# A change to a kernel

A Trainium2 kernel in raw Bass. Each change is traced through the code before it is run; then its result is given, and at the end why.

## The inputs

The reference program's inputs, by name, type and shape:

~~~text
L0_attn_x: float32 [16, 256, 128]
L0_attn_W_qkv: float32 [3072, 128]
L0_attn_b_qkv: float32 [3072]
L0_attn_W_o: float32 [128, 1024]
L0_attn_b_o: float32 [128]
L0_ffn_w_gate: int32 [384, 128]
L0_ffn_w_up: int32 [384, 128]
L0_ffn_w_down: int32 [128, 384]
L1_attn_W_qkv: float32 [128, 384]
L1_attn_b_qkv: float32 [384]
L1_attn_W_out: float32 [128, 128]
L1_attn_b_out: float32 [128]
L1_ffn_w_gate: int32 [384, 128]
L1_ffn_w_up: int32 [384, 128]
L1_ffn_w_down: int32 [128, 384]
L2_attn_Wq: float32 [128, 128]
L2_attn_Wk: float32 [128, 128]
L2_attn_Wv: float32 [128, 128]
L2_ffn_router_w: float32 [128, 4]
L2_ffn_router_b: float32 [4]
L2_ffn_wq: float32 [4, 128, 128]
L2_ffn_bq: float32 [4, 128]
L2_ffn_wk: float32 [4, 128, 128]
L2_ffn_bk: float32 [4, 128]
L2_ffn_wv: float32 [4, 128, 128]
L2_ffn_bv: float32 [4, 128]
L2_ffn_wo: float32 [4, 128, 128]
L2_ffn_bo: float32 [4, 128]
L3_attn_qkv_w: float32 [128, 384]
L3_attn_qkv_b: float32 [384]
L3_attn_out_w: float32 [128, 128]
L3_attn_out_b: float32 [128]
L3_ffn_k0: bool [256, 512]
L3_ffn_k1: bool [512, 512]
L3_ffn_k2: bool [512, 128]
L3_ffn_s0: float32 []
L3_ffn_s1: float32 []
L3_ffn_s2: float32 []
~~~

## The kernel

This version passes the check below. Parts that the changes do not touch are left out, as marked.

~~~python
from contextlib import ExitStack
import numpy as np
import concourse.bass as bass
from concourse import mybir
F32 = mybir.dt.float32
BF16 = mybir.dt.bfloat16
I32 = mybir.dt.int32
U8 = mybir.dt.uint8
ALU = mybir.AluOpType
ACT = mybir.ActivationFunctionType
AX_X = mybir.AxisListType.X
P = 128
D = 128
BATCHES = 16
SEQ = 256
# ... lines 16 to 18 left out
HEADS = 16
HD = 8
SLOT = 32
# ... lines 22 to 27 left out
EXPERTS = 4
# ... lines 29 to 32 left out
FREQS = D // 2 + 1
# ... lines 34 to 37 left out
class Plan:
    def __init__(self, jobs, weights, unroll, first, rounds, drain, misc_uses=()):
        self.jobs, self.weights, self.unroll, self.first = jobs, weights, unroll, first
        self.rounds, self.drain, self.misc_uses = rounds, drain, misc_uses
class Weights:
    def __init__(self, wq=None, wk=None, wv=None, wo=None, bq=None, bk=None, bqk=None, bv=None, bo=None, bo_parts=None, wq2=None, wk2=None,
                 rot_bias=None, tables=None, router=None, router_b=None, exp_scale=1.0, ones_value=1.0,
                 gate=None, up=None, down=None, kqv=None, back=None, k0=None, k1=None, k2=None, s=None):
        self.wq, self.wk, self.wv, self.wo, self.bq, self.bk, self.bqk, self.bv, self.bo = wq, wk, wv, wo, bq, bk, bqk, bv, bo
        self.bo_parts, self.wq2, self.wk2, self.rot_bias, self.tables = bo_parts, wq2, wk2, rot_bias, tables
# ... lines 48 to 53 left out
def stage(nc, ctx, name):
    held = []
    def sem(n):
        held.append(ctx.enter_context(nc.semaphore(f"{name}_{n}")))
        return held[-1]
    def sb(n, shape, dt=F32):
        return ctx.enter_context(nc.sbuf_tensor(f"{name}_{n}", shape, dt))
# ... lines 61 to 84 left out
def layer_norm(nc, m, name, rms=False, add_to_x=False, first=False, meanwhile=None):
    with ExitStack() as ctx:
        sem, sb, begin = stage(nc, ctx, name)
# ... lines 88 to 94 left out
        xn_ready, turned_ready, xT_written, x_added = sem("xn_ready"), sem("turned_ready"), sem("xT_written"), sem("x_added")
# ... lines 96 to 99 left out
        def _(dve):
# ... lines 101 to 117 left out
            dve.tensor_tensor(tmp, dif, dif, ALU.mult).then_inc(dve_step, 1)
            n[0] = 3
            then_wait(dve.tensor_tensor(var, stats[:, :, 2], stats[:, :, 5], ALU.add))
            then_wait(dve.scalar_tensor_tensor(out=var, in0=tmp, scalar=float(D // 4), in1=var, op0=ALU.mult, op1=ALU.add))
            if rms:
                then_wait(dve.tensor_scalar(guarded, var, (1.0 + RMS_EPS) / D, RMS_EPS * LN_EPS, ALU.mult, ALU.add))
            else:
                then_wait(dve.tensor_scalar(guarded, var, 1.0 / D, LN_EPS, ALU.mult, ALU.add))
            dve.tensor_scalar(mean, mean, 0.5, None, ALU.mult).then_inc(guarded_ready, 1)
            dve.wait_ge(guarded_ready, 1)
            dve.wait_ge(root_ready, 1)
            then_wait(dve.reciprocal(rstd, root))
            then_wait(dve.tensor_tensor(tmp, rstd, rstd, ALU.mult))
            then_wait(dve.tensor_tensor(tmp, tmp, guarded, ALU.mult))
            then_wait(dve.tensor_scalar(tmp, tmp, -0.5, 1.5, ALU.mult, ALU.add))
            then_wait(dve.tensor_tensor(rstd, rstd, tmp, ALU.mult))
            def group(b, turns):
                g = b if turns is None else turns * 2 + (b + 2)
                if turns is not None:
                    dve.wait_ge(turned_ready, turns * 2 + (b + 1))
                    if add_to_x:
                        dve.wait_ge(x_added, turns * 2 + (b + 1))
                for k in range(4):
                    last = dve.tensor_scalar(xn[:, b, k, :], m.x4[:, g, k, :], by_group(mean)[:, g, k:k + 1], by_group(rstd)[:, g, k:k + 1],
                                             ALU.subtract, ALU.mult)
# ... lines 143 to 148 left out
        def _(act):
            act.wait_ge(dve_step, 6)
            act.activation(root, guarded, ACT.Sqrt).then_inc(root_ready, 1)
            with act.Fori(0, GROUPS // 2) as r:
                for b in range(2):
                    act.wait_ge(turned_ready, r * 2 + (b + 1))
                    act.activation(m.xT8[:, r * 2 + b, :], turned[b][:, :], ACT.Copy).then_inc(xT_written, 1)
        @block.tensor
        def _(pe):
            def group(b, turns):
# ... lines 159 to 163 left out
                t.then_inc(turned_ready, 1)
            in_pairs(pe, group)
class Step:
    def __init__(self, plan, at, turns):
        self.plan, self.at = plan, at
        self.turns = turns
        self.past = turns * plan.unroll if turns is not None else 0
    def has(self, off):
        return 0 <= self.at + off < self.plan.jobs
    def known(self, off, least=0):
        return self.at + off >= least
    def n(self, off, per=1, plus=0):
        return self.past * per + ((self.at + off) * per + plus)
    def parity(self, off):
        return (self.at + off) % 2
    def quarter(self, off):
        return (self.at + off) % 4
    def expert(self, off):
        return (self.at + off) % self.plan.weights
    def batch(self, off):
        b = (self.at + off) // self.plan.weights
        return b if self.turns is None else self.turns * (self.plan.unroll // self.plan.weights) + b
    def use(self, kind, off):
        uses = self.plan.misc_uses
        kinds = [k for k, _ in uses]
        mine = kinds.index(kind)
        step = self.at + off - uses[mine][1]
        n = sum(0 <= at + o < self.plan.jobs for at in range(-LEAD, step) for _, o in uses)
        n += sum(0 <= step + o < self.plan.jobs for _, o in uses[:mine + 1])
        past = self.turns * (self.plan.unroll * len(uses) // 2) if self.turns is not None else 0
        return (n - 1) % 2, past + (n + 1) // 2
def wait_alone(engine, sem, value, passed):
    engine.wait_ge(sem, value)
    engine.sem_inc(passed, 1)
def pipeline(engine, plan, step):
    for at in range(-LEAD, plan.first):
        step(Step(plan, at, None))
    with engine.Fori(0, plan.rounds) as turns:
        for u in range(plan.unroll):
            step(Step(plan, plan.first + u, turns))
    for at in range(plan.first + plan.rounds * plan.unroll, plan.jobs + plan.drain):
        step(Step(plan, at, None))
# ... lines 206 to 212 stand in the diff
        projections = 2 if rotary else 1
        raw = sb("raw", [P, projections, 2, SEQ])
        turned = sb("turned", [P, 2, SEQ]) if rotary else None
        rest = sb("rest", [P, 2, SEQ])
        parts = sb("parts", [P, 2, 3, SEQ], BF16)
        stackq, stackk, values = m.stackq, m.stackk, m.values
        probs = sb("probs", [P, HEADS, 2 * SEQ])
        rowmax = sb("rowmax", [P, 2, HEADS, 2])
        maxdif = sb("maxdif", [P, 2, HEADS])
        negmax = sb("negmax", [P, 2, 2, 2, PAIRS], BF16)
        negmaxT = sb("negmaxT", [2 * HEADS, SEQ], BF16)
        oT = sb("oT", [P, 2, SEQ])
        rden = sb("rden", [P, 2, 2, 8])
        y = sb("y", [P, 2, D])
        yT = sb("yT", [P, SEQ])
        psS = [ctx.enter_context(nc.psum_tensor(f"{name}_psS{k}", [P, 512], F32)) for k in range(2)]
        psT = [ctx.enter_context(nc.psum_tensor(f"{name}_psT{k}", [P, 512], F32)) for k in range(2)]
        psO = [ctx.enter_context(nc.psum_tensor(f"{name}_psO{k}", [P, 512], F32)) for k in range(2)]
        shared = [ctx.enter_context(nc.psum_tensor(f"{name}_shared{k}", [P, 512], F32)) for k in range(2)]
        scratch = nc.dram_tensor(f"{name}_scratch", (2, 2, 6, P, SEQ), BF16, kind="Internal").ap()
        stats_done = sem("stats_done")
        ones_set, mask_cleared, tokens_ready = sem("ones_set"), sem("mask_cleared"), sem("tokens_ready")
# ... lines 235 to 241 stand in the diff
        negmax_step, negmax_ready = sem("negmax_step"), sem("negmax_ready")
        maxrow_ready = sem("maxrow_ready")
        shifted_ready, exp_done = sem("shifted_ready"), sem("exp_done")
        pv_ready, oT_ready, rden_ready = sem("pv_ready"), sem("oT_ready"), sem("rden_ready")
        stack_inc, saved_inc = 16 * (4 + (1 if masked else 0)), 16 * 6
        def place(h):
            return h // 4 % 2, 4 * (h // 8) + h % 4
        def shifted_head(u):
            return (-1, u + 4) if u < 12 else (0, u - 12)
        def wait_taken(engine, s, kind, off):
            bank, count = s.use(kind, off)
            engine.wait_ge(misc_taken[bank], count)
        def wait_taken_alone(engine, s, kind, off, passed):
            bank, count = s.use(kind, off)
            wait_alone(engine, misc_taken[bank], count, passed)
        def wait_full(engine, s, kind, off):
            bank, count = s.use(kind, off)
            engine.wait_ge(misc_full[bank], count)
            return shared[bank], misc_taken[bank]
        block = begin()
        @block.sync
        def _(sp):
# ... lines 264 to 266 left out
            def max_rows(s):
# ... lines 268 to 270 left out
                for g in range(2):
                    r = GROUP_ROWS * g + MAX_ROW
                    sp.dma_start(stackq[r:r + 2, s.quarter(0), :, :], negmaxT[HEADS * g:HEADS * (g + 1), :]).then_inc(maxrow_ready, 16)
            def save(s):
# ... lines 275 to 277 left out
                to = scratch[s.parity(3)].rearrange("qk product p t -> qk p product t")
                for part, at, products in ((0, 0, 3), (1, 3, 2), (2, 5, 1)):
                    sp.dma_start(to[0, :, at:at + products, :], parts[:, 0, 0:products, :]).then_inc(parts_saved, 16)
                    sp.dma_start(to[1, :, at:at + products, :], parts[:, 1, part:part + 1, :].to_broadcast([P, products, SEQ])).then_inc(parts_saved, 16)
            def stacks(s):
                b = s.quarter(2)
# ... lines 284 to 286 left out
                if s.known(2, 4):
                    wait_alone(sp, shifted_ready, s.n(-2, HEADS, HEADS), sp_passed)
                src = scratch[s.parity(2)].rearrange("qk product (g d h) t -> qk g product d (h t)", g=2, h=PAIRS)
                for g in range(2):
                    rows = slice(GROUP_ROWS * g, GROUP_ROWS * g + MASK_ROW)
                    sp.dma_start(stackq[rows, b, :, :], src[0, g, :, :, :]).then_inc(stack_ready, 16)
                    sp.dma_start(stackk[rows, b, :, :], src[1, g, :, :, :]).then_inc(stack_ready, 16)
                if masked:
                    row = m.mask_dram[s.batch(2), s.expert(2)]
                    sp.dma_start(stackk[MASK_ROW:P:GROUP_ROWS, b, :, :],
                                 row.unsqueeze(0).unsqueeze(0).to_broadcast([2, PAIRS, SEQ])).then_inc(stack_ready, 16)
# ... lines 298 to 300 left out
                if s.has(0):
                    max_rows(s)
                if s.has(3):
                    save(s)
            pipeline(sp, plan, step)
        @block.tensor
        def _(pe):
            pe.wait_ge(ones_set, 1)
            if clear_mask:
                pe.wait_ge(mask_cleared, 32)
            def fill(s, kind, off):
                bank, count = s.use(kind, off)
# ... lines 313 to 324 stand in the diff
                    mm = pe.matmul(ps[:, t * D:(t + 1) * D], xcur[:, s.quarter(0), t * P:(t + 1) * P],
                                   w.wv[:, s.expert(0), :], start=True, stop=True)
                mm.then_inc(full, 1)
            def scores_part(s, u, t):
                i, pr = place(u)
                r, b = GROUP_ROWS * i, s.quarter(1)
                return pe.matmul(psS[u % 2][:, t * SEQ:(t + 1) * SEQ], stackq[r:r + MAX_ROW, b, pr, t * P:(t + 1) * P],
                                 stackk[r:r + MAX_ROW, b, pr, :], start=True, stop=True, tile_position=(r, 0))
            def shifted_part(s, u, t):
                off, h = shifted_head(u)
                i, pr = place(h)
                r, b = GROUP_ROWS * i, s.quarter(off)
                return pe.matmul(psT[u % 2][:, t * SEQ:(t + 1) * SEQ], stackk[r:r + ZERO_ROW, b, pr, t * P:(t + 1) * P],
                                 stackq[r:r + ZERO_ROW, b, pr, :], start=True, stop=True, tile_position=(r, 0))
            def score_pair(s, u):
                off, h = shifted_head(u)
                if s.has(1):
                    if u == 0:
                        pe.wait_ge(stack_ready, s.n(1, stack_inc, stack_inc))
                    if s.known(1, 1) or u >= 2:
                        pe.wait_ge(max_done, s.n(1, HEADS, u - 1))
                if s.has(off):
                    if h == 0:
                        pe.wait_ge(maxrow_ready, s.n(0, 32, 32))
                    if s.known(off, 1) or h >= 2:
                        pe.wait_ge(exp_done, s.n(off, HEADS, h - 1))
                for t in range(2):
                    if s.has(1):
                        a = scores_part(s, u, t)
                        if t == 1:
                            a.then_inc(scores_ready, 1)
                    if s.has(off):
# ... lines 357 to 375 stand in the diff
                for t in range(2):
                    for half in range(2):
                        c = (2 * t + half) * P
                        mm = pe.transpose(ps[:, c:c + P], oT[:, half, t * P:(t + 1) * P], m.identity[:, :])
                mm.then_inc(full, 1)
            def turn_max(s):
                pe.wait_ge(negmax_ready, s.n(0, 1, 1))
                ps, full = fill(s, "m", 0)
                for t in range(2):
                    mm = pe.transpose(ps[0:2 * HEADS, 0:P].bitcast(BF16)[:, t * P:(t + 1) * P],
                                      negmax[:, t, :, :, :].rearrange("p g a h -> p (g a h)"), m.identity_bf[:, :])
                mm.then_inc(full, 1)
            def turn_y(s):
                wait_taken(pe, s, "o", -2)
                ps, full = fill(s, "y", -2)
# ... lines 391 to 439 stand in the diff
                    return
                act.wait_ge(shifted_ready, s.n(off, HEADS, h + 1))
                if h % 4 == 0 and s.known(off, 1):
                    act.wait_ge(pv_ready, s.n(off, 4, h // 4 - 3))
                act.activation(probs[:, h, :], psT[u % 2][:, :], ACT.Exp, scale=w.exp_scale).then_inc(exp_done, 1)
            def copy_oT(s, off, half):
                act.wait_ge(pv_ready, s.n(off, 4, 2 * half + 2))
                if s.known(off, 1):
                    wait_taken(act, s, "o", off - 1)
                act.activation(oT[:, half, :], psO[half][:, 0:SEQ], ACT.Copy).then_inc(oT_ready, 1)
            def copy_max(s):
                ps, taken = wait_full(act, s, "m", 0)
                if s.known(0, 1):
                    act.wait_ge(maxrow_ready, s.n(0, 32))
                act.activation(negmaxT[:, :], ps[0:2 * HEADS, 0:P].bitcast(BF16), ACT.Copy).then_inc(taken, 1)
            def copy_yT(s):
                ps, taken = wait_full(act, s, "y", -2)
                if s.known(-2, 1):
                    wait_taken(act, s, "out", -3)
                act.activation(yT[:, :], ps[:, 0:SEQ], ACT.Copy).then_inc(taken, 1)
            def step(s):
# ... lines 461 to 476 stand in the diff
        def _(dve):
            for i in range(2):
                last = dve.memset(values[:, :, :, 8 * i:8 * i + 8, 9 * i + HD:9 * i + HD + 1], w.ones_value)
            last.then_inc(ones_set, 1)
            def maxima(s, u):
                dve.wait_ge(scores_ready, s.n(1, HEADS, u + 1))
                if u == 0 and s.known(1, 2):
                    dve.wait_ge(negmax_ready, s.n(1, 1, -1))
                dve.tensor_reduce(rowmax[:, s.parity(1), u, :], psS[u % 2][:, :].rearrange("p (t k) -> p t k", t=2),
                                  AX_X, ALU.max).then_inc(max_done, 1)
            def write_values(s):
                ps, taken = wait_full(dve, s, "v", 0)
                if s.known(0, 2):
                    dve.wait_ge(pv_ready, s.n(0, 4, -4))
                e = s.expert(0)
                for i in range(2):
                    of = slice(D // 2 * i, D // 2 * (i + 1))
                    put = dve.tensor_tensor(values[:, s.parity(0), :, 8 * i:8 * i + 8, 9 * i:9 * i + HD],
# ... lines 495 to 513 stand in the diff
                if s.known(-2, 1):
                    wait_taken(dve, s, "out", -3)
                b, e = s.batch(-2), s.expert(-2)
                if masked:
                    for t in range(2):
                        u = dve.scalar_tensor_tensor(out=m.x32[:, b, t, :], in0=ps[:, t * D:(t + 1) * D],
                                                     scalar=m.gate[:, b, t, e:e + 1], in1=m.x32[:, b, t, :],
                                                     op0=ALU.mult, op1=ALU.add)
                else:
                    u = dve.tensor_tensor(m.x16[:, b, :], ps[:, 0:SEQ], m.x16[:, b, :], ALU.add)
                u.then_inc(taken, 1)
            def output_stats(s):
                wait_taken(dve, s, "out", -2)
                batch_stats(dve, m, s.batch(-2)).then_inc(stats_done, 1)
            def step(s):
# ... lines 529 to 542 stand in the diff
            def tokens(s):
                if s.known(4, 4):
                    wait_taken_alone(pool, s, "v", 0, pool_passed)
                pool.tensor_copy(xcur[:, s.quarter(4), :], m.xT16[:, s.batch(4), :]).then_inc(tokens_ready, 1)
            def turn(s):
                for which in range(2):
                    wait_taken_alone(pool, s, ("qk", "qk2")[which], 3, pool_passed)
                    pool.tensor_tensor(raw[:, which, :, :], raw[:, which, :, :], w.tables[:, which, :, :], ALU.mult).then_inc(turned_ready, 1)
                wait_alone(pool, turned_ready, s.n(3, 3, 2), pool_passed)
                if s.known(3, 1):
                    wait_alone(pool, rest_ready, s.n(3), pool_passed)
                pool.tensor_tensor(turned[:, :, :], raw[:, 0, :, :], raw[:, 1, :, :], ALU.add).then_inc(turned_ready, 1)
                wait_alone(pool, turned_ready, s.n(3, 3, 3), pool_passed)
            def split(s):
                if rotary:
                    turn(s)
                    whole = turned[:, :, :]
                else:
                    wait_taken_alone(pool, s, "qk", 3, pool_passed)
                    whole = raw[:, 0, :, :]
                if s.known(3, 1):
                    wait_alone(pool, parts_saved, s.n(3, saved_inc), pool_passed)
                pool.tensor_copy(parts[:, :, 0, :], whole).then_inc(high_ready, 1)
                wait_alone(pool, high_ready, s.n(3, 1, 1), pool_passed)
# ... lines 567 to 571 left out
            def split_max(s):
                wait_alone(pool, max_done, s.n(0, HEADS, HEADS), pool_passed)
                if s.known(0, 1):
                    wait_taken_alone(pool, s, "m", -1, pool_passed)
                for i in range(2):
                    mx = rowmax[:, s.parity(0), :, :].rearrange("p (c g j) t -> p g t c j", c=2, g=2)[:, i, :, :, :]
                    high = negmax[:, :, i, 0, :].rearrange("p t (c j) -> p t c j", c=2)
                    last = pool.tensor_scalar(high, mx, -1.0, None, ALU.mult)
# ... lines 580 to 588 left out
                pool.tensor_scalar(negmax[:, :, :, 1, :], maxdif[:, :, :].rearrange("p t (g h) -> p t g h", g=2), -1.0, None, ALU.mult).then_inc(negmax_ready, 1)
# ... lines 590 to 597 left out
def attention64(nc, m, w):
    jobs = BATCHES * L0_PAIRS
    plan = Plan(jobs=jobs, weights=L0_PAIRS, unroll=L0_PAIRS, first=L0_PAIRS + 2,
                           rounds=BATCHES - 2, drain=2)
    with ExitStack() as ctx:
        sem, sb, begin = stage(nc, ctx, "a64")
        xcur = sb("xcur", [P, SEQ])
# ... lines 605 to 608 left out
        probs = sb("probs", [P, 2, 2, 384])
# ... lines 610 to 616 left out
        tokens_ready = sem("tokens_ready")
        qk_projected, q_ready, k_ready = sem("qk_projected"), sem("q_ready"), sem("k_ready")
        v_projected, v_ready, scores_ready, negmax_ready = sem("v_projected"), sem("v_ready"), sem("scores_ready"), sem("negmax_ready")
        exp_done, rsum_ready, vr_ready = sem("exp_done"), sem("rsum_ready"), sem("vr_ready")
        pv_ready, zT_ready, out_done, x_updated = sem("pv_ready"), sem("zT_ready"), sem("out_done"), sem("x_updated")
# ... lines 622 to 628 left out
        def _(pool):
            def step(s):
                if s.has(2) and (s.at + 2) % L0_PAIRS == 0:
                    if s.known(2, 1):
                        wait_alone(pool, v_projected, s.n(2), pool_passed)
                    pool.tensor_copy(xcur[:, :], m.xT16[:, s.batch(2), :]).then_inc(tokens_ready, 1)
                if s.has(-1):
                    wait_alone(pool, rsum_ready, s.n(-1, 1, 1), pool_passed)
                    if s.known(-1, 2):
                        wait_alone(pool, pv_ready, s.n(-1, 1, -1), pool_passed)
                    pool.tensor_tensor(vr[:, s.parity(-1), :, :], v[:, s.parity(-1), :, :],
                                       rsum[:, s.parity(-1), :].unsqueeze(2).to_broadcast([P, 4, L0_HD]), ALU.mult).then_inc(vr_ready, 1)
            pipeline(pool, plan, step)
        @block.tensor
        def _(pe):
            pe.wait_ge(m.l0_loaded, m.l0_loads)
            def scores(s):
# ... lines 646 to 648 left out
                if s.known(0, 2):
                    pe.wait_ge(exp_done, s.n(0, 2, -2))
                for h in range(2):
                    diagonal = psS[a][h][:, :].rearrange("p (t c) -> p t c", t=2)[:, :, 0:P]
                    pe.matmul(diagonal, m.identity_bf[:, :], m.causal[:, :].unsqueeze(1).to_broadcast([P, 2, P]),
                              start=True, stop=False, skip_group_check=True)
                for h in range(2):
                    r = slice(64 * h, 64 * h + 64)
                    pe.matmul(psS[a][h][:, 0:SEQ], kT[r, a, 0:P], qT[r, a, :], start=False, stop=False,
                              tile_position=(64 * h, 0), skip_group_check=True)
                for h in range(2):
                    r = slice(64 * h, 64 * h + 64)
                    pe.matmul(psS[a][h][:, SEQ:384], kT[r, a, P:SEQ], qT[r, a, P:SEQ], start=False, stop=True,
                              tile_position=(64 * h, 0), skip_group_check=True).then_inc(scores_ready, 1)
            def project(s):
                p = s.expert(1)
                if p == 0:
                    pe.wait_ge(tokens_ready, s.batch(1) + 1)
# ... lines 667 to 669 left out
                pe.matmul(psQ[:, 0:SEQ], w.wq[:, p * P:(p + 1) * P], xcur[:, :], start=True, stop=True)
                pe.matmul(psQ[:, SEQ:512], w.wk[:, p * P:(p + 1) * P], xcur[:, :], start=True, stop=True).then_inc(qk_projected, 1)
                if s.known(1, 1):
                    pe.wait_ge(v_ready, s.n(1))
                for t in range(2):
                    mm = pe.matmul(psV[:, t * P:(t + 1) * P], xcur[:, t * P:(t + 1) * P], w.wv[:, p * P:(p + 1) * P], start=True, stop=True)
                mm.then_inc(v_projected, 1)
            def prob_values(s):
                b = s.parity(-1)
                pe.wait_ge(vr_ready, s.n(-1, 1, 1))
                if s.known(-1, 1):
                    pe.wait_ge(zT_ready, s.n(-1))
                for h in range(2):
                    pe.matmul(psZ[64 * h:64 * h + 64, P:SEQ], vr[:, b, 2 * h + 1, :], probs[:, b, h, SEQ:384], start=True, stop=False,
                              tile_position=(0, 64 * h), skip_group_check=True)
                for h in range(2):
                    mm = pe.matmul(psZ[64 * h:64 * h + 64, 0:SEQ], vr[:, b, 2 * h, :], probs[:, b, h, 0:SEQ], start=False, stop=True,
                                   tile_position=(0, 64 * h), skip_group_check=True)
                mm.then_inc(pv_ready, 1)
            def project_out(s):
                p, b = s.expert(-2), s.parity(-2)
                pe.wait_ge(zT_ready, s.n(-2, 1, 1))
                if p == 0 and s.at - 2 >= L0_PAIRS:
                    pe.wait_ge(x_updated, s.batch(-2))
                for t in range(2):
                    mm = pe.matmul(psX[:, t * D:(t + 1) * D], zT[:, b, t * P:(t + 1) * P], w.wo[:, p, :],
                                   start=(p == 0 and t == 0), stop=False, skip_group_check=True)
                mm.then_inc(out_step, 1)
                if p == L0_PAIRS - 1:
                    for t in range(2):
                        mm = pe.matmul(psX[:, t * D:(t + 1) * D], m.ones[:, :], w.bo[:, :], start=False, stop=True, skip_group_check=True)
                    mm.then_inc(out_done, 1)
            def step(s):
# ... lines 703 to 706 left out
                if s.has(-2):
                    project_out(s)
                if s.has(-1):
                    prob_values(s)
            pipeline(pe, plan, step)
        @block.scalar
        def _(act):
            def step(s):
                if s.has(0):
                    a = s.parity(0)
                    for h in range(2):
                        act.wait_ge(negmax_ready, s.n(0, 2, h + 1))
                        if h == 0 and s.known(0, 2):
                            act.wait_ge(pv_ready, s.n(0, 1, -1))
                        act.activation(probs[:, a, h, 0:SEQ], psS[a][h][:, 0:SEQ], ACT.Exp, bias=negmax[:, a, 2 * h:2 * h + 1],
                                       accum_out=sums[:, a, 2 * h:2 * h + 1])
                        act.activation(probs[:, a, h, SEQ:384], psS[a][h][:, SEQ:384], ACT.Exp, bias=negmax[:, a, 2 * h + 1:2 * h + 2],
                                       accum_out=sums[:, a, 2 * h + 1:2 * h + 2]).then_inc(exp_done, 1)
                if s.has(-1):
                    act.wait_ge(pv_ready, s.n(-1, 1, 1))
# ... lines 727 to 731 left out
        def _(dve):
            dve.wait_ge(m.l0_loaded, m.l0_loads)
            def step(s):
                if s.has(0):
                    a = s.parity(0)
                    for h in range(2):
                        dve.wait_ge(scores_ready, s.n(0, 2, h + 1))
                        if s.known(0, 2):
                            dve.wait_ge(exp_done, s.n(0, 2, h - 3))
# ... lines 741 to 747 left out
                if s.has(0):
                    dve.wait_ge(exp_done, s.n(0, 2, 2))
                    if s.known(0, 2):
                        dve.wait_ge(vr_ready, s.n(0, 1, -1))
                    dve.reciprocal(rsum[:, s.parity(0), :], sums[:, s.parity(0), :]).then_inc(rsum_ready, 1)
# ... lines 753 to 773 left out
def swiglu(nc, m, name, w):
    with ExitStack() as ctx:
        sem, sb, begin = stage(nc, ctx, name)
# ... lines 777 to 784 left out
        plan = Plan(jobs=GROUPS, weights=1, unroll=2, first=2, rounds=(GROUPS - 3) // 2, drain=1)
        def bank(s, c):
            return (s.at * HCH + c) % 2
        @block.tensor
        def _(pe):
            def step(s):
                for c in range(HCH):
# ... lines 792 to 797 left out
                    if c == 0 and s.has(-1):
# ... lines 799 to 802 left out
                        for t in range(4):
                            for k in range(HCH):
                                mm = pe.matmul(out[h][:, t * D:(t + 1) * D], hidden[:, h, k, t * P:(t + 1) * P], w.down[:, k, :],
                                               start=(k == 0), stop=(k == HCH - 1))
                        mm.then_inc(out_ready, 1)
# ... lines 808 to 820 left out
        def _(dve):
            def step(s):
                for c in range(HCH):
                    if s.has(0):
# ... lines 825 to 828 left out
                        dve.tensor_tensor(hidden[:, s.parity(0), c, :], silu[:, b, :], up[b][:, :], ALU.mult).then_inc(hidden_ready, 1)
# ... lines 830 to 837 left out
def sign_mlp(nc, m, w):
    CH = FF3 // P
    with ExitStack() as ctx:
        sem, sb, begin = stage(nc, ctx, "mlp")
# ... lines 842 to 852 left out
        plan = Plan(jobs=GROUPS, weights=1, unroll=2, first=2, rounds=(GROUPS - 4) // 2, drain=1)
        @block.tensor
        def _(pe):
            def step(s):
                for c in range(CH):
                    if s.has(1):
# ... lines 859 to 862 left out
                        for part in range(3):
                            mm = pe.matmul(banks0[c % 2][:, :], w.k0[:, c * P:(c + 1) * P], xp[:, s.parity(1), part, :],
                                           start=(part == 0), stop=(part == 2))
                        mm.then_inc(p0, 1)
                    if c == 2 and s.has(-1):
# ... lines 868 to 870 left out
                        for t in range(4):
                            for k in range(CH):
                                mm = pe.matmul(out[s.parity(-1)][:, t * D:(t + 1) * D], h1[:, s.parity(-1), k, t * P:(t + 1) * P], w.k2[:, k, :],
                                               start=(k == 0), stop=(k == CH - 1))
                        mm.then_inc(out_ready, 1)
                    if s.has(0):
# ... lines 877 to 880 left out
                        for k in range(CH):
                            for part in range(3):
                                mm = pe.matmul(banks1[c % 2][:, :], w.k1[:, k, c * P:(c + 1) * P], h0p[s.parity(0)][:, k, part, :],
                                               start=(k == 0 and part == 0), stop=(k == CH - 1 and part == 2))
                        mm.then_inc(p1, 1)
# ... lines 886 to 915 left out
        def _(dve):
            def step(s):
                for c in range(CH):
                    if c == 3 and s.has(-1):
                        g = s.batch(-1)
                        dve.wait_ge(out_ready, s.n(-1, 1, 1))
                        dve.scalar_tensor_tensor(out=m.xg[:, g, :], in0=out[s.parity(-1)][:, :], scalar=w.s[:, 2:3], in1=m.xg[:, g, :],
                                                 op0=ALU.mult, op1=ALU.add).then_inc(x_updated, 1)
# ... lines 924 to 929 left out
                    if s.has(0):
# ... lines 931 to 933 left out
                        dve.tensor_scalar(h1[:, s.parity(0), c, :], banks1[c % 2][:, :], w.s[:, 1:2], 0.0, ALU.mult, ALU.max).then_inc(h1_ready, 1)
# ... lines 935 to 942 left out
def fourier_attention(nc, m, w):
    F2 = 2 * FREQS
    with ExitStack() as ctx:
        sem, sb, begin = stage(nc, ctx, "fft")
        xcur = sb("xcur", [P, 2, SEQ])
# ... lines 948 to 962 left out
        tokens_ready, projected, kqv_ready, dve_step, power_ready, size_ready = (
            sem("tokens_ready"), sem("projected"), sem("kqv_ready"), sem("dve_step"), sem("power_ready"), sem("size_ready"))
# ... lines 965 to 969 left out
        plan = Plan(jobs=BATCHES, weights=1, unroll=2, first=3, rounds=(BATCHES - 6) // 2, drain=0)
# ... lines 971 to 974 left out
        def _(pool):
            def step(s):
                if s.has(3):
                    if s.known(3, 2):
                        wait_alone(pool, projected, s.n(1, 1, 1), pool_passed)
                    pool.tensor_copy(xcur[:, s.parity(3), :], m.xT16[:, s.batch(3), :]).then_inc(tokens_ready, 1)
            pipeline(pool, plan, step)
        @block.tensor
        def _(pe):
            def step(s):
                if s.has(0):
# ... lines 986 to 989 left out
                    for i in range(2):
# ... lines 991 to 993 left out
                        mm = pe.matmul(o[:, P:SEQ], kv[:, a, 1, f], m.upto[:, 0:P], start=False, stop=True, skip_group_check=True)
                    mm.then_inc(total_ready, 1)
                if s.has(2):
# ... lines 997 to 1000 left out
                    for t in range(2):
                        mm = pe.matmul(psP[t][:, 0:3 * F2], xcur[:, c, t * P:(t + 1) * P], w.kqv[:, :], start=True, stop=True)
                    mm.then_inc(projected, 1)
                if s.has(0):
# ... lines 1005 to 1007 left out
                    for t in range(2):
                        for i in range(2):
                            mm = pe.matmul(psX[:, t * D:(t + 1) * D], final[:, i, t * P:(t + 1) * P], w.back[:, i, :], start=(i == 0), stop=(i == 1))
                    mm.then_inc(out_ready, 1)
                if s.has(1):
# ... lines 1013 to 1016 left out
                    for i in range(2):
                        for t in range(2):
                            mm = pe.transpose(psQ[0:FREQS, i * SEQ + t * P:i * SEQ + (t + 1) * P],
# ... lines 1020 to 1099 left out
def router(nc, m, w):
    with ExitStack() as ctx:
        sem, sb, begin = stage(nc, ctx, "router")
# ... lines 1103 to 1114 left out
        psT = ctx.enter_context(nc.psum_tensor("router_psT", [P, 512], F32))
# ... lines 1116 to 1120 left out
        def _(pe):
# ... lines 1122 to 1126 left out
            for t in range(TILES):
                mm = pe.transpose(psT[:, EXPERTS * t:EXPERTS * (t + 1)], logitsT[:, t * P:(t + 1) * P], m.identity[0:EXPERTS, 0:EXPERTS])
# ... lines 1129 to 1208 left out
def load(nc, m, a):
# ... lines 1210 to 1228 left out
    m.ones_bf = sb("ones_bf", [P, P], BF16)
    m.values = sb("values", [P, 2, 2, HEADS, SLOT])
    loads = []
    def held(name, shape, src, dt=F32):
        t = sb(name, shape, dt)
        full = t[tuple(slice(None) for _ in shape)]
# ... lines 1235 to 1243 left out
    l0 = W(wq=held("l0_wq", [P, 1024], a["l0_w"][:, 0]), wk=held("l0_wk", [P, 1024], a["l0_w"][:, 1]), wv=held("l0_wv", [P, 1024], a["l0_w"][:, 2]),
           bqk=held("l0_bqk", [P, L0_PAIRS, 3], a["l0_bqk"]), bv=held("l0_bv", [P, 1024], bcast(a["l0_bv"], 1024)),
           wo=held("l0_wo", [P, L0_PAIRS, D], a["l0_wo"]), bo=row_matrix("l0_bo", [P, D], a["l0_bo"].unsqueeze(0)))
# ... lines 1247 to 1254 left out
    def heads8(name, weights):
        return dict(wq=held(f"{name}_wq", [P, weights, D], a[f"{name}_wq"]), wk=held(f"{name}_wk", [P, weights, D], a[f"{name}_wk"]),
# ... lines 1257 to 1259 left out
                    bo_parts=sb(f"{name}_bo_parts", [P, 3, weights, D], BF16))
# ... lines 1261 to 1263 left out
    l3 = W(**heads8("l3", 1), wq2=held("l3_wq2", [P, 1, D], a["l3_wq2"]), wk2=held("l3_wk2", [P, 1, D], a["l3_wk2"]),
           rot_bias=held("l3_rb", [P, 4], a["l3_rb"]), tables=held("l3_tables", [P, 2, 2, SEQ], a["c_rotary"]), exp_scale=1.0, ones_value=1.0)
# ... lines 1266 to 1277 left out
        sem, _, begin = stage(nc, inner, "load")
# ... lines 1279 to 1309 left out
    def prepare():
        with ExitStack() as inner:
            sem, _, begin = stage(nc, inner, "prepare")
            made, folded, split_step = sem("made"), sem("folded"), sem("split_step")
            psF = inner.enter_context(nc.psum_tensor("prepare_psF", [P, 512], F32))
            block = begin()
            @block.tensor
            def _(pe):
                pe.wait_ge(m.rest_loaded, m.rest_loads)
                for i in range(3):
                    mm = pe.matmul(psF[:, i * 2 * FREQS:(i + 1) * 2 * FREQS], fold_in[:, i, :], dft[:, :], start=True, stop=True)
# ... lines 1321 to 1374 left out
def constants():
# ... lines 1376 to 1380 left out
    weight = np.where((f == 0) | (f == FREQS - 1), 1.0, 2.0)[:, None] / D
# ... lines 1382 to 1445 left out
~~~

## The check

Each version is built for the chip and then run in the instruction-level simulator with its race detector on. The run must end, and the outputs must be finite and agree with the reference within bounds. A version can fail by a data race, a semaphore race, a deadlock, NaN or inf, wrong values, a read of memory that it has not written, or a refusal by the build. The simulator fills memory that was never written with NaN and refuses most reads of bytes that still belong to an earlier tile.

## Change 1, to the kernel above

~~~diff
--- before.py
+++ after.py
@@ -206,7 +206,7 @@
 def attention8(nc, m, name, w, weights=1, rotary=False, masked=False, clear_mask=False):
     jobs, unroll, first = BATCHES * weights, 4, 4
     plan = Plan(jobs, weights, unroll, first, rounds=(jobs - LEAD - first) // unroll, drain=2)
-    plan.misc_uses = [("qk", 3)] + ([("qk2", 3)] if rotary else []) + [("o", -2), ("m", 0), ("y", -2), ("out", -2), ("v", 0)]
+    plan.misc_uses = [("qk", 3)] + ([("qk2", 3)] if rotary else []) + [("m", 0), ("o", -2), ("v", 0), ("y", -2), ("out", -2)]
     with ExitStack() as ctx:
         sem, sb, begin = stage(nc, ctx, name)
         xcur = sb("xcur", [P, 4, SEQ])
@@ -235,7 +235,7 @@
         sp_passed, pool_passed = sem("sp_passed"), sem("pool_passed")
         misc_full = [sem("misc_full0"), sem("misc_full1")]
         misc_taken = [sem("misc_taken0"), sem("misc_taken1")]
-        turned_ready, raw_ready, high_ready = sem("turned_ready"), sem("raw_ready"), sem("high_ready")
+        turned_ready, high_ready = sem("turned_ready"), sem("high_ready")
         rest_ready, middle_ready = sem("rest_ready"), sem("middle_ready")
         parts_ready, parts_saved, stack_ready = sem("parts_ready"), sem("parts_saved"), sem("stack_ready")
         scores_ready, max_done = sem("scores_ready"), sem("max_done")
@@ -313,12 +313,19 @@
                 if s.turns is not None or count > 1:
                     pe.wait_ge(misc_taken[bank], count - 1)
                 return shared[bank], misc_full[bank]
-            def project_qk(s, kind, wq, wk):
-                pe.wait_ge(tokens_ready, s.n(3, 1, 1))
-                ps, full = fill(s, kind, 3)
-                xc = xcur[:, s.quarter(3), :]
-                pe.matmul(ps[:, 0:SEQ], wq[:, s.expert(3), :], xc, start=True, stop=True)
-                pe.matmul(ps[:, SEQ:2 * SEQ], wk[:, s.expert(3), :], xc, start=True, stop=True).then_inc(full, 1)
+            def project_qk(s, kind, which, weight):
+                if which == 0:
+                    pe.wait_ge(tokens_ready, s.n(3, 1, 1))
+                    ps, full = fill(s, kind, 3)
+                else:
+                    ps, full = bank_of(s, kind, 3)
+                mm = pe.matmul(ps[:, which * SEQ:(which + 1) * SEQ], weight[:, s.expert(3), :], xcur[:, s.quarter(3), :],
+                               start=True, stop=True)
+                if which == 1:
+                    mm.then_inc(full, 1)
+            def bank_of(s, kind, off):
+                bank, count = s.use(kind, off)
+                return shared[bank], misc_full[bank]
             def project_v(s):
                 ps, full = fill(s, "v", 0)
                 for t in range(2):
@@ -357,19 +364,20 @@
                         b = shifted_part(s, u, t)
                         if t == 1:
                             b.then_inc(shifted_ready, 1)
-            def prob_values(s, k):
+            def prob_values(s, k, t):
                 half, i = k // 2, k % 2
-                if k == 0:
-                    wait_taken(pe, s, "v", -1)
-                pe.wait_ge(exp_done, s.n(-1, HEADS, 4 * k + 4))
-                if i == 0 and s.known(-1, 1):
-                    pe.wait_ge(oT_ready, s.n(-1, 2, half - 1))
-                for t in range(2):
-                    for j in range(4):
-                        mm = pe.matmul(psO[half][SLOT * j:SLOT * (j + 1), 0:SEQ], values[:, s.parity(-1), t, 8 * i + 4 * half + j, :],
-                                       probs[:, 4 * k + j, t * SEQ:(t + 1) * SEQ], start=(t == 0 and i == 0), stop=(t == 1 and i == 1),
-                                       tile_position=(0, SLOT * j), skip_group_check=True)
-                mm.then_inc(pv_ready, 1)
+                if t == 0:
+                    if k == 0:
+                        wait_taken(pe, s, "v", -1)
+                    pe.wait_ge(exp_done, s.n(-1, HEADS, 4 * k + 4))
+                    if i == 0 and s.known(-1, 1):
+                        pe.wait_ge(oT_ready, s.n(-1, 2, half - 1))
+                for j in range(4):
+                    mm = pe.matmul(psO[half][SLOT * j:SLOT * (j + 1), 0:SEQ], values[:, s.parity(-1), t, 8 * i + 4 * half + j, :],
+                                   probs[:, 4 * k + j, t * SEQ:(t + 1) * SEQ], start=(t == 0 and i == 0), stop=(t == 1 and i == 1),
+                                   tile_position=(0, SLOT * j), skip_group_check=True)
+                if t == 1:
+                    mm.then_inc(pv_ready, 1)
             def turn_output(s):
                 pe.wait_ge(oT_ready, s.n(-2, 2, 2))
                 ps, full = fill(s, "o", -2)
@@ -391,49 +399,58 @@
                 for t in range(2):
                     mm = pe.transpose(ps[:, t * P:(t + 1) * P], y[:, t, :], m.identity[:, :])
                 mm.then_inc(full, 1)
-            def project_out(s):
-                wait_taken(pe, s, "y", -2)
-                ps, full = fill(s, "out", -2)
+            def project_out(s, t):
+                if t == 0:
+                    wait_taken(pe, s, "y", -2)
+                    ps, full = fill(s, "out", -2)
+                else:
+                    ps, full = bank_of(s, "out", -2)
                 e = s.expert(-2)
-                for t in range(2):
-                    for k in range(3):
-                        pe.matmul(ps[:, t * D:(t + 1) * D], m.ones_bf[:, 0:P], w.bo_parts[:, k, e, :], start=(k == 0), stop=False)
-                    mm = pe.matmul(ps[:, t * D:(t + 1) * D], yT[:, t * P:(t + 1) * P], w.wo[:, e, :], start=False, stop=True)
-                mm.then_inc(full, 1)
+                for k in range(3):
+                    pe.matmul(ps[:, t * D:(t + 1) * D], m.ones_bf[:, 0:P], w.bo_parts[:, k, e, :], start=(k == 0), stop=False)
+                mm = pe.matmul(ps[:, t * D:(t + 1) * D], yT[:, t * P:(t + 1) * P], w.wo[:, e, :], start=False, stop=True)
+                if t == 1:
+                    mm.then_inc(full, 1)
             def step(s):
                 for u in range(HEADS):
                     score_pair(s, u)
+                    if u % 2 == 1 and s.has(-1):
+                        prob_values(s, u // 4, u // 2 % 2)
                     if u == 0 and s.has(3):
-                        project_qk(s, "qk", w.wq, w.wk)
+                        project_qk(s, "qk", 0, w.wq)
                         if rotary:
-                            project_qk(s, "qk2", w.wq2, w.wk2)
-                    if u == 2 and s.has(-2):
-                        turn_output(s)
-                    if u % 4 == 3 and s.has(-1):
-                        prob_values(s, u // 4)
+                            project_qk(s, "qk", 1, w.wk)
+                    if u == 2 and s.has(3):
+                        if rotary:
+                            project_qk(s, "qk2", 0, w.wq2)
+                            project_qk(s, "qk2", 1, w.wk2)
+                        else:
+                            project_qk(s, "qk", 1, w.wk)
                     if u == 4 and s.has(0):
                         turn_max(s)
                     if u == 6 and s.has(-2):
+                        turn_output(s)
+                    if u == 8 and s.has(0):
+                        project_v(s)
+                    if u == 10 and s.has(-2):
                         turn_y(s)
-                    if u == 9 and s.has(-2):
-                        project_out(s)
-                    if u == 12 and s.has(0):
-                        project_v(s)
+                    if u in (12, 14) and s.has(-2):
+                        project_out(s, (u - 12) // 2)
             pipeline(pe, plan, step)
         @block.scalar
         def _(act):
-            def copy_qk(s, kind, which):
+            def copy_qk(s, kind, which, k):
                 ps, taken = wait_full(act, s, kind, 3)
-                if which == 0 and s.known(3, 1):
+                if which == 0 and k == 0 and s.known(3, 1):
                     if rotary:
                         act.wait_ge(turned_ready, s.n(3, 3))
                     else:
                         act.wait_ge(rest_ready, s.n(3))
                 e = s.expert(3)
-                for k in range(2):
-                    bias = w.rot_bias[:, 2 * which + k:2 * which + k + 1] if rotary else (w.bq, w.bk)[k][:, e:e + 1]
-                    c = act.activation(raw[:, which, k, :], ps[:, k * SEQ:(k + 1) * SEQ], ACT.Identity, bias=bias)
-                c.then_inc(taken, 1)
+                bias = w.rot_bias[:, 2 * which + k:2 * which + k + 1] if rotary else (w.bq, w.bk)[k][:, e:e + 1]
+                c = act.activation(raw[:, which, k, :], ps[:, k * SEQ:(k + 1) * SEQ], ACT.Identity, bias=bias)
+                if k == 1:
+                    c.then_inc(taken, 1)
             def exponential(s, u):
                 off, h = shifted_head(u)
                 if not s.has(off):
@@ -461,16 +478,16 @@
                 for u in range(HEADS):
                     if u == 0 and s.has(-2):
                         copy_oT(s, -2, 1)
-                    if u == 5 and s.has(0):
+                    if u == 6 and s.has(0):
                         copy_max(s)
-                    if u == 7 and s.has(-2):
+                    if u == 12 and s.has(-2):
                         copy_yT(s)
                     exponential(s, u)
-                    if u == 1 and s.has(3):
-                        copy_qk(s, "qk", 0)
-                        if rotary:
-                            copy_qk(s, "qk2", 1)
-                    if u == 8 and s.has(-1):
+                    if rotary and u in (1, 2) and s.has(3):
+                        copy_qk(s, "qk", 0, u - 1)
+                    if u in (3, 4) and s.has(3):
+                        copy_qk(s, "qk2" if rotary else "qk", 1 if rotary else 0, u - 3)
+                    if u == 9 and s.has(-1):
                         copy_oT(s, -1, 0)
             pipeline(act, plan, step)
         @block.vector
@@ -495,19 +512,21 @@
                                             ps[:, 0:2 * D].rearrange("p (t c) -> p t c", t=2)[:, :, of].rearrange("p t (h d) -> p t h d", d=HD),
                                             w.bv[:, e, of].rearrange("p (h d) -> p h d", d=HD).unsqueeze(1).to_broadcast([P, 2, 8, HD]), ALU.add)
                 put.then_inc(taken, 1)
-            def normalise(s):
+            def normalise(s, i):
                 ps, taken = wait_full(dve, s, "o", -2)
-                if s.known(-2, 1):
+                if i == 0 and s.known(-2, 1):
                     wait_taken(dve, s, "y", -3)
                 o = ps[:, :].rearrange("p (t h c) -> p t h c", t=2, c=SLOT)
-                for i in range(2):
-                    r = dve.reciprocal(rden[:, i, :, :], o[:, :, :, 9 * i + HD])
-                r.then_inc(rden_ready, 1)
+                if i == 0:
+                    for g in range(2):
+                        r = dve.reciprocal(rden[:, g, :, :], o[:, :, :, 9 * g + HD])
+                    r.then_inc(rden_ready, 1)
+                    return
                 dve.wait_ge(rden_ready, s.n(-2, 1, 1))
-                for i in range(2):
-                    of = slice(D // 2 * i, D // 2 * (i + 1))
-                    u = dve.tensor_tensor(y[:, :, of].rearrange("p t (h d) -> p t h d", d=HD), o[:, :, :, 9 * i:9 * i + HD],
-                                          rden[:, i, :, :].unsqueeze(3).to_broadcast([P, 2, 8, HD]), ALU.mult)
+                for g in range(2):
+                    of = slice(D // 2 * g, D // 2 * (g + 1))
+                    u = dve.tensor_tensor(y[:, :, of].rearrange("p t (h d) -> p t h d", d=HD), o[:, :, :, 9 * g:9 * g + HD],
+                                          rden[:, g, :, :].unsqueeze(3).to_broadcast([P, 2, 8, HD]), ALU.mult)
                 u.then_inc(taken, 1)
             def add_output(s):
                 ps, taken = wait_full(dve, s, "out", -2)
@@ -529,14 +548,14 @@
                 for u in range(HEADS):
                     if s.has(1):
                         maxima(s, u)
-                    if u == 3 and s.has(-2):
-                        normalise(s)
-                    if u == 10 and s.has(-2):
+                    if u in (7, 8) and s.has(-2):
+                        normalise(s, u - 7)
+                    if u == 10 and s.has(0):
+                        write_values(s)
+                    if u == 15 and s.has(-2):
                         add_output(s)
-                    if u == 11 and s.has(-2) and s.expert(-2) == weights - 1:
-                        output_stats(s)
-                    if u == 13 and s.has(0):
-                        write_values(s)
+                        if s.expert(-2) == weights - 1:
+                            output_stats(s)
             pipeline(dve, plan, step)
         @block.gpsimd
         def _(pool):
~~~

### Trace

1. Hunks in order.
- `misc_uses`: reorders claims of `shared[0/1]` to qk, [qk2], m, o, v, y, out, which alters counts on `misc_full`/`misc_taken`.
- Semaphore `raw_ready` is dropped.
- `project_qk` is cut into halves `which` 0 and 1; new `bank_of` returns the bank without a wait.
- `prob_values` gets `t`: one key tile per call into `psO[half]`, with `pv_ready` on t=1.
- `project_out` gets `t`. The PE `step` places qk at u=0 and 2, prob_values at odd u, m 4, o 6, v 8, y 10, out 12 and 14.
- `copy_qk` gets `k`.
- ACT `step`: copy_max at 6, copy_yT 12, copy_qk 1 to 4, copy_oT half 0 at 9.
- `normalise` gets `i`: reciprocals, then products.
- DVE `step`: normalise 7 and 8, values 10, add and stats 15.

2. Does PE claim banks in the order `use` counts? PE takes qk at u=0, qk2 at u=2 (rotary), m 4, o 6, v 8, y 10, out 12. The list has the same order and the same offsets: 3, 3, 0, -2, 0, -2, -2. Lengths are 6 and 7; `past` is `turns * (4*6//2)` = 12 or `4*7//2` = 14, both whole, and a round has 24 or 28 uses, so bank parity repeats. In a full non-rotary step that starts on bank 0, the banks are qk 0, m 1, o 0, v 1, y 0, out 1. `bank_of` calls the same `s.use`, so the second halves land in the bank the first half claimed, and no other fill lies between. Order agrees.

3. Are the increments of `misc_taken` still ordered, given that ACT and DVE both raise it? `fill` waits for `count - 1` on that bank, then the last matmul raises `misc_full`, and only then does the one consumer raise `misc_taken`. Use c cannot be taken before use c-1. For split uses the `fill` comes with half 0 and the `misc_full` increment with half 1 (`if which == 1`, `if t == 1`), so there is still one increment per use. A wait for count c is met by one increment only.

4. Prologue and drain. At step 0 the uses present are qk, m, v: v shares a bank with qk and waits for its taking at ACT u=4; PE asks at u=8. In step `jobs` only o, y, out remain: o waits for the previous y, y for the previous out, out for this o. All were issued earlier on their engines, and `0 <= at + o < jobs` matches the `has` guards.

5. PSUM data of the split qk. `start=True, stop=True` on columns 0:256, later on 256:512. The second clears written-bits of the whole 2 KiB bank but, as the Trainium skill's PSUM page states, not data; the first half is already complete. ACT reads after `wait_full`, which follows both halves, so PE never writes the bank while ACT reads it. The same holds for `project_out`: t=0 ends its group (`stop=True`) before t=1's `start=(k == 0)`.

6. `xcur` is read at u=2 without a fresh wait. `tokens_ready` was awaited at u=0 on the same queue, and the next overwrite of that quarter waits for "v" of the job four back from the new one, whose project_v comes three steps after its qk. Ordered.

7. `prob_values`: `u // 4, u // 2 % 2` gives u=1 (0,0), 3 (0,1), 5 (1,0), 7 (1,1), 9 (2,0), 11 (2,1), 13 (3,0), 15 (3,1). All eight come out, in the old order. Start falls at (0,0) and (2,0), stop at (1,1) and (3,1), on quadrant j of `psO[half]`. The matmuls now interleaved write psS, psT or `shared`, so no other start clears a psO bit. `pv_ready` rises four times per job.

8. Are its `exp_done` waits reachable at the earlier u? k=0 at u=1 needs heads 0 to 3, exponentials of the previous step's u=12..15. k=1 at u=5 needs 8 heads: ACT u=0..3. k=2 at u=9: ACT through 7. k=3 at u=13: ACT through 11. PE has issued those shifted parts by then. `oT_ready` for half 1 at u=9 needs ACT u=0. No cycle there.

9. Do `probs` and `values` stay safe? Exp of head 0 at u=12 waits `pv_ready` for group 0 of the preceding job, raised at PE u=3, t=1. `write_values` at DVE u=10 waits `s.n(0, 4, -4)`, all groups of job at-2, the last user of that parity, finished in step at-1; prob_values in flight reads the other parity. Closed by those waits.

10. Could ACT and PE deadlock? Non-rotary: copy_qk k=1 follows exponential(4), which needs score_pair(4); that is issued before turn_max at u=4. Even if pool splits before split_max (its step order is left out), qk is taken without turn_max. PE u=6 needs qk (rotary qk2) taken: ACT u=4. PE u=8 needs m taken: ACT u=6, fed from PE u=4. PE u=10 needs o taken: DVE u=8, fed from PE u=6. PE u=12 needs y taken: copy_yT stands before exponential(12) and needs only PE u=10; `out` also needs v taken, DVE u=10. ACT u=9 waits for "o" of job at-2, DVE u=8, which needs only scores 8; score_pair(8) needs exponentials through u=6. DVE u=15 needs PE u=14, and score_pair(14) needs maxima through u=12. Rotary qk2 at u=2 needs the previous out, DVE u=15 of the prior step, reachable from PE u=15. The SP side: maxrow for PE u=12 follows copy_max at ACT u=6. Every edge points to earlier work.

11. `raw`: the wait sits at which=0, k=0, before all four writes of a rotary job; turned_ready at `s.n(3, 3)` covers the prior job's three operations. Non-rotary passes which=0 with k=0 first, so `rest_ready` is awaited. `taken` rides on k=1, and the skill's PSUM page calls ScalarE's queue strict FIFO, so k=0 has finished too. The argument `u - 3` gives 0, 1.

12. `normalise`: i=0 raises `rden_ready` once per job, i=1 waits `s.n(-2, 1, 1)` before the products. `y` is overwritten after the i=0 wait on "y", -3, ahead on the same queue. Bank "o" is released only after i=1, and maxima(8) between touches psS and `rowmax`. The read of oT at PE u=6 precedes copy_oT half 0 of the next job through the "o" wait.

13. `add_output` then `output_stats` back to back: the latter begins with `wait_taken(dve, s, "out", -2)`, so its read waits for the add. yT is rewritten only after "out", -3 is taken. No operand form, dtype or space changes.

14. `raw_ready` has no use in printed lines; split's left-out lines 567 to 571 cannot be checked, and the printed part of split waits on qk taken instead.

15. Weighing: no fault was found on any engine. The riskiest new access is the second half of qk written through `bank_of` without a wait; `fill` at u=0 and the single `full` at `which == 1` close it. The forecast is that the run ends with right values.

Verdict before the run: it passes the check (chance of passing: 91 in 100).

### Result

The version passed the check. It also gave the right result on a Trainium2 chip.

## Why change 1 passed

A near version failed with a data race:

~~~text
PsumBankConflict: PSUM bank conflict (core 0): Activation READ(a1_shared0) and the earlier PE WRITE(a1_shared0) both use PSUM bank 6, partitions 0-31, and nothing orders them: the earlier instruction is PE instruction #2325 and engine Activation is only synchronized with PE instructions through #2324.
Prior Instruction I-3901 :  PE Matmult out=[dt.float32@a1_shared0_set+256:[[512, 128], [1, 256]]] in=[dt.float32@a1_xcur_set:[[1024, 128], [1, 256]], dt.float32@l1_wk_set:[[128, 128], [1, 128]]] start_tensor_calc=True stop_tensor_calc=True tile_size=(128, 128) tile_position=(0, 0)  update:S[a1_misc_full0]++1
[cut]
~~~

From that version to this one (the hunks that bear on the fault; 3 others are left out):

~~~diff
--- before.py
+++ after.py
@@ -320,6 +320,8 @@
                 else:
                     ps, full = bank_of(s, kind, 3)
-                pe.matmul(ps[:, which * SEQ:(which + 1) * SEQ], weight[:, s.expert(3), :], xcur[:, s.quarter(3), :],
-                          start=True, stop=True).then_inc(full if which == 1 else half_full, 1)
+                mm = pe.matmul(ps[:, which * SEQ:(which + 1) * SEQ], weight[:, s.expert(3), :], xcur[:, s.quarter(3), :],
+                               start=True, stop=True)
+                if which == 1:
+                    mm.then_inc(full, 1)
             def bank_of(s, kind, off):
                 bank, count = s.use(kind, off)
@@ -436,10 +441,5 @@
         def _(act):
             def copy_qk(s, kind, which, k):
-                if k == 0:
-                    bank, count = s.use(kind, 3)
-                    ps, taken = shared[bank], misc_taken[bank]
-                    act.wait_ge(half_full, s.n(3, projections, which + 1))
-                else:
-                    ps, taken = wait_full(act, s, kind, 3)
+                ps, taken = wait_full(act, s, kind, 3)
                 if which == 0 and k == 0 and s.known(3, 1):
                     if rotary:
~~~

The riskiest spot is the split projection. Both halves of one `qk` use write the same bank of `shared`, columns 0:256 and 256:512, with other PE work between them when not `rotary`.

The near version's first half raised `half_full`. Of PE's signals for that bank, `copy_qk` with `k == 0` waited for that one and not for `full`, so ACT could read columns 0:256 while PE wrote the rest. Its message fits: PE #2325 writes `a1_shared0` from column 256 with `l1_wk` and raises `a1_misc_full0`, while the Activation read is ordered only through #2324. The read's columns are cut off, so that it is the `k == 0` copy, and that #2324 is at or after the first half, is likely.

The deciding rule is in the message and on the Trainium skill's PSUM page: two engines in one bank and quadrant conflict, even at disjoint columns. Distinct columns therefore protect nothing.

The passing version raises `full` only under `if which == 1:`, and both copies start with `ps, taken = wait_full(act, s, kind, 3)`, so no ACT read precedes the second matmul. `c.then_inc(taken, 1)` under `if k == 1:` and the wait in `fill` keep PE's next fill of that bank behind both reads. The other split uses signal the same way: `project_out` raises `full` at `t == 1`, and `normalise` raises `taken` after the products.

The trace in hindsight. The forecast was right. Step 5 decided it: ACT reads after `wait_full`, "which follows both halves"; step 15 names the `which == 1` increment that closes it. The recounts hold: 24 or 28 uses a round, `past` 12 or 14, eight `prob_values` calls, three `turned_ready` increments a job. Step 11's inference from "strict FIFO" to "k=0 has finished too" goes further than the page, which speaks of the queue; the pass settles it for the simulator, and the chip's right result shows no harm there. Step 10's remark on pool order and step 14 on `raw_ready` rested on left-out lines; the completed run settles both.

To carry over. When one PSUM bank's fill is split into parts issued at different times, check that no other engine's read of any column of that bank, in a quadrant that a later part writes, is released before the last part's matmul unless PE waits for that read before its next part, and that the bank is handed back only after the last read.
